# A change to a kernel

A Trainium2 kernel in raw Bass for eight cores. Each change is traced through the code before it is run; then its result is given, and at the end why.

## The inputs

The reference program's inputs, by name, type and shape, before any split over the cores:

~~~text
x: float32 [2, 2048, 512]
ctx_1024: float32 [2, 77, 512]
mask_BxS2_if1: int32 [2, 77]
L0_attn_W_q: float32 [512, 512]
L0_attn_W_k: float32 [512, 512]
L0_attn_W_v: float32 [512, 512]
L0_xattn_Wq: float32 [512, 512]
L0_xattn_Wk: float32 [512, 512]
L0_xattn_Wv: float32 [512, 512]
L0_xattn_Wo: float32 [512, 512]
L0_ffn_w1: float32 [2048, 512]
L0_ffn_b1: float32 [2048]
L0_ffn_w2: float32 [512, 2048]
L0_ffn_b2: float32 [512]
L1_attn_W_q: float32 [512, 512]
L1_attn_W_k: float32 [512, 512]
L1_attn_W_v: float32 [512, 512]
L1_attn_W_o: float32 [512, 512]
L1_attn_beta_param: float32 [16]
L1_xattn_w_sim: float32 [1536]
L1_xattn_b_sim: float32 [1]
L1_xattn_W_qv: float32 [2048, 512]
L1_xattn_b_qv: float32 [512]
L1_ffn_ln_scale: float32 [512]
L1_ffn_ln_bias: float32 [512]
L1_ffn_attn_w: float32 [512, 512]
L1_ffn_attn_b: float32 [512]
L1_ffn_gate_w: float32 [8, 512]
L1_ffn_w1: float32 [8, 512, 2048]
L1_ffn_b1: float32 [8, 2048]
L1_ffn_w2: float32 [8, 2048, 512]
L1_ffn_b2: float32 [8, 512]
L1_ffn_next_w: float32 [512, 512]
L1_ffn_next_b: float32 [512]
~~~

## The kernel

This version passes the check below. Parts that the changes do not touch are left out, as marked.

~~~python
from contextlib import ExitStack
import concourse.bass as bass
from concourse import mybir
F32 = mybir.dt.float32
BF16 = mybir.dt.bfloat16
I32 = mybir.dt.int32
ALU = mybir.AluOpType
ACT = mybir.ActivationFunctionType
AX_X = mybir.AxisListType.X
P = 128
B = 2
CORES = 8
PARTS = CORES // B
S = 2048
D = 512
DC = D // P
TB = S // P
OWN = TB // PARTS
LN_EPS = 1e-5
K = 77
H = 16
DK = D // H
HC = P // DK
NEG = -1e30
CONTEXT_AT = 5
F = 4 * D
# ... lines 27 to 30 left out
def run_stages(eng, stages, n=TB):
    for i in range(n + max(lag for lag, _ in stages)):
        for lag, stage in stages:
            if 0 <= i - lag < n:
                stage(i - lag, (i - lag) % 2)
def reached(eng, sem, t, k=1, per=1):
    eng.wait_ge(sem, t * per + k)
def freed(eng, sem, t, k=1, per=1, back=2, n=TB):
    t = min(t - back, n - 1)
    if t >= 0:
        eng.wait_ge(sem, t * per + k)
# ... lines 42 to 47 left out
class Phase:
# ... lines 49 to 52 left out
    def sb(self, name, shape, dt=F32):
        return self.ctx.enter_context(self.nc.sbuf_tensor(f"{self.name}_{name}", shape, dt))
    def banks(self, n=8):
        return self.ctx.enter_context(self.nc.psum_tensor(f"{self.name}_banks", [P, n, 512], F32))
# ... lines 57 to 63 left out
def l0_attention(nc, d, x, own, store, q_hat, gf, x0, ffn, ffn_raw, ffn_in, ident, ones, minus_half, consts):
    with ExitStack() as ctx:
        ph = Phase(nc, ctx, "a0")
# ... lines 67 to 92 left out
        ps = ph.banks()
        psT, psG = ps[:, 0], ps[:, 7]
# ... lines 95 to 116 left out
        block = ctx.enter_context(nc.Block())
# ... lines 118 to 141 left out
        def _(pool):
            nc.gpsimd.memset(acc, 0.0).then_inc(acc_zero, 1)
            nc.gpsimd.memset(x0.keys[:], 0.0).then_inc(keys_zero, 1)
# ... lines 145 to 173 left out
        def _(dve):
            def normalise(t, p):
# ... lines 176 to 217 left out
        def _(act):
            for j in range(3):
                act.dma_start(w[:, j], d["w_a0"][:, j]).then_inc(w_in[j], 16)
            def high_weights(t, p):
                for j in ((0,), (1, 2))[t] if t < 2 else ():
                    act.wait_ge(w_in[j], 16)
                    nc.scalar.copy(wh[:, j], w[:, j]).then_inc(wh_ready, 1)
            def high_x(t, p):
                reached(act, xnT_psum, t)
                freed(act, proj, t, 3, 3)
                nc.scalar.copy(xh[:, p].rearrange("p c t -> p (c t)"), psT).then_inc(xh_ready, 1)
            def square_sums(t, p):
# ... lines 230 to 238 left out
                nc.scalar.copy(v_sb[:, p, :], psV(p)).then_inc(act_qkv, 1)
            def context(t, p):
                if t == CONTEXT_AT:
                    act.wait_ge(k_psum, 1)
                    act.wait_ge(keys_zero, 1)
                    for g in range(HC):
                        r = slice(g * DK, (g + 1) * DK)
                        nc.scalar.activation(x0.keys[r, :, g * K:(g + 1) * K],
                                             psG[r, 0:DC * K].rearrange("p (j k) -> p j k", j=DC),
                                             ACT.Copy, scale=float(DK) ** -0.5).then_inc(k_kept, 1)
                if t == CONTEXT_AT + 1:
                    act.wait_ge(v_psum, 1)
                    nc.scalar.copy(x0.values[:].rearrange("k h n -> k (h n)"), psG[0:K]).then_inc(v_kept, 1)
                for n, (raw, arrived) in enumerate(((wq_raw, x0_in[0]), (wo_raw, x0_in[3]))):
                    if t == CONTEXT_AT + 2 + n:
                        act.wait_ge(arrived, 16)
                        nc.scalar.copy(x0.wh[:, n], raw).then_inc(wqo_high, 1)
            run_stages(act, [(1, high_x), (0, high_weights), (2, square_sums), (2, context)])
        @block.tensor
        def _(pe):
# ... lines 259 to 277 left out
            def context(t, p):
# ... lines 279 to 286 left out
                if t == CONTEXT_AT + 1:
                    pe.wait_ge(x0_in[2], 16)
                    pe.wait_ge(k_kept, HC)
# ... lines 290 to 299 left out
        self.keys = ph.sb("keys", [P, DC, HC * K])
        self.values = ph.sb("values", [K, H, DK])
# ... lines 302 to 313 left out
def l0_cross_attention(nc, d, x, q_hat, gf, x0, ffn, ident, identb, ones, minus_half, eps, consts):
    with ExitStack() as ctx:
        ph = Phase(nc, ctx, "x0")
# ... lines 317 to 321 left out
        qT = ph.sb("qT", [P, 2, DC, P])
# ... lines 323 to 329 left out
        inv = ph.sb("inv", [P, 2, H])
        pT = ph.sb("pT", [K, 2, HC, P])
        ah = ph.sb("ah", [P, 2, DC, P], BF16)
        al = ph.sb("al", [P, 2, DC, P], BF16)
        sums = ph.sb("sums", [P, 2, 4])
# ... lines 335 to 342 left out
        ps = ph.banks()
        psT, psQ, psV, psY = ps[:, 0], ps[:, 1], ps[:, 6], ps[:, 7]
        psS = lambda j: ps[:, 2 + j % 2, 0:HC * K].rearrange("t (n k) -> t n k", n=HC)
        psW = psY[:, 0:2]
        psP = lambda g: ps[0:K, 4 + g % 2]
# ... lines 348 to 359 left out
        block = ctx.enter_context(nc.Block())
# ... lines 361 to 388 left out
        def _(dve):
            def statistics(t, p):
# ... lines 391 to 399 left out
            def normalise(t, p):
# ... lines 401 to 404 left out
            def low_xn(t, p):
# ... lines 406 to 409 left out
            def tops(chunks):
                def stage(t, p):
                    for j in chunks:
                        reached(dve, scores, t, j + 1, DC)
                        freed(dve, exp_ready, t, j + 1, DC)
                        nc.vector.tensor_reduce(ntop[:, p, j * HC:(j + 1) * HC], psS(j), AX_X, ALU.max,
                                                negate=True).then_inc(top_ready, 1)
                return stage
            def divide(half):
                def stage(t, p):
                    heads = slice(half * H // 2, (half + 1) * H // 2)
                    reached(dve, exp_ready, t, 2 * half + 2, DC)
                    nc.vector.reciprocal(inv[:, p, heads], total[:, p, heads]).then_inc(inv_ready, 1)
# ... lines 423 to 427 left out
            def low_a(t, p):
# ... lines 429 to 432 left out
            def residual(t, p):
                reached(dve, y_psum, t)
                nc.vector.tensor_tensor(x[:, t], psY, x[:, t], ALU.add).then_inc(x_added, 1)
            def weight_means(t, p):
                if t == MEAN_AT - 1:
                    dve.wait_ge(summed, FFN_CHUNKS)
                    nc.vector.tensor_reduce(sum1[:], sums[:], AX_X, ALU.add).then_inc(sum_ready, 1)
                if t == MEAN_AT:
                    dve.wait_ge(sum_psum, 1)
                    nc.vector.tensor_scalar(mean[:], psW, 1.0 / (D * F), 1e-5, ALU.mult, ALU.max).then_inc(mean_ready, 1)
# ... lines 443 to 494 left out
        def _(act):
            def keep_qT(t, p):
                reached(act, qT_psum, t)
                freed(act, scores, t, DC, DC)
                nc.scalar.copy(qT[:, p].rearrange(flat), psQ).then_inc(qT_ready, 1)
            def exponentials(chunks):
# ... lines 501 to 511 left out
            def high_xn(t, p):
                reached(act, xnT_psum, t)
                freed(act, qT_psum, t)
                nc.scalar.copy(xh[:, p].rearrange(flat), psT).then_inc(xh_ready, 1)
            def keep_pT(chunks):
                def stage(t, p):
                    for g in chunks:
# ... lines 519 to 523 left out
                        nc.scalar.copy(pT[:, g % 2].rearrange("k n t -> k (n t)"), psP(g)).then_inc(pT_ready, 1)
                return stage
            def high_a(t, p):
                reached(act, attnT_psum, t)
                freed(act, y_psum, t)
                nc.scalar.copy(ah[:, p].rearrange(flat), psV).then_inc(ah_ready, 1)
            def weight_sums(t, p):
                for u in range(2 * t, min(2 * t + 2, FFN_CHUNKS)):
# ... lines 532 to 534 left out
                    nc.scalar.activation(ffn.ternary(0), ffn.raw(u), ACT.Abs,
                                         accum_out=sums[:, u // 4, u % 4:u % 4 + 1]).then_inc(summed, 1)
# ... lines 537 to 542 left out
        def _(pe):
            def turn_xn(t, p):
# ... lines 545 to 558 left out
            def queries(t, p):
# ... lines 560 to 608 left out
            def weight_sum(t, p):
                if t == MEAN_AT:
                    pe.wait_ge(sum_ready, 1)
                    pe.wait_ge(x_added, MEAN_AT - 4)
# ... lines 613 to 618 left out
        self.first = ph.sb("first", [P, 2, F], BF16)
# ... lines 620 to 633 left out
def l0_ffn(nc, d, x, ffn, inf, attn_in, ident, identb, ones, minus_half, eps, consts):
    with ExitStack() as ctx:
        ph = Phase(nc, ctx, "f0")
# ... lines 637 to 639 left out
        ps = ph.banks()
# ... lines 641 to 656 left out
        psT = ps[:, 0, 0:D // 2].bitcast(BF16)
        psH = lambda n: ps[:, 1 + n]
        psU = [ps[:, 5 + n].bitcast(BF16) for n in range(2)]
# ... lines 660 to 667 left out
        block = ctx.enter_context(nc.Block())
# ... lines 669 to 671 left out
        def _(sp):
# ... lines 673 to 676 left out
            sp.dma_start(inf.beta[:], d["beta"]).then_inc(inf.loaded, 16)
            sp.dma_start(inf.mine[:], d["mine"]).then_inc(inf.loaded, 16)
        @block.gpsimd
        def _(pool):
            nc.gpsimd.memset(inv_f[:], 1.0 / F).then_inc(made, 1)
# ... lines 682 to 712 left out
            def clear(t, p):
                if t == 0:
# ... lines 715 to 717 left out
                    for s in range(2):
                        pool.wait_ge(causal_made, 1 + s)
                        half = inf.causal[s * SEG:(s + 1) * SEG]
                        nc.gpsimd.affine_select(out=half, in_=half, compare_op=ALU.is_ge, fill=NEG, base=0,
                                                pattern=[[-1, SEG]], channel_multiplier=1).then_inc(causal_made, 1)
# ... lines 723 to 730 left out
        def _(dve):
            def statistics(t, p):
# ... lines 733 to 738 left out
            def normalise(t, p):
# ... lines 740 to 794 left out
            def residual(t, p):
                reached(dve, y_psum, t)
                reached(dve, b2_added, t)
                nc.vector.scalar_tensor_tensor(out=x[:, t], in0=psY, scalar=sh[:, p:p + 1], in1=x[:, t],
                                               op0=ALU.mult, op1=ALU.add).then_inc(x_added, 1)
            run_stages(dve, [(1, late(normalise)), (1, late(top_x)), (3, bound_h), (3, inverse_h), (3, scale_h), (2, bias),
                             (0, late(statistics)), (1, late(bound_x)), (0, late(mean_and_variance)), (1, late(quantise)),
                             (2, top_h),
                             (4, residual)])
        @block.scalar
        def _(act):
            def keep_qxT(t, p):
                reached(act, qxT_psum, t)
                freed(act, h_psum, t, 4, 4)
                nc.scalar.copy(qxT[:, p].rearrange("p c t -> p (c t)"), psT).then_inc(qxT_ready, 1)
            def keep_qhT(t, p):
                freed(act, y_psum, t)
                for n in range(2):
                    reached(act, qhT_psum, t, n + 1, 2)
                    nc.scalar.copy(qhT[:, p, 8 * n:8 * n + 8].rearrange("p c t -> p (c t)"), psU[n]).then_inc(qhT_ready, 1)
# ... lines 815 to 830 left out
            run_stages(act, [(3, scale_h), (2, gelu), (1, late(integers_of_x)), (2, square), (1, keep_qxT), (3, keep_qhT)])
        @block.tensor
        def _(pe):
            def turn_x(t, p):
# ... lines 835 to 837 left out
                freed(pe, qxT_ready, t, back=1)
                for c in range(DC):
                    mm = nc.tensor.transpose(psT[:, c * P:(c + 1) * P], tile[:, c * P:(c + 1) * P], identb[:])
                mm.then_inc(qxT_psum, 1)
            def turn_h(t, p):
                reached(pe, qh_ready, t)
                for n in range(2):
                    freed(pe, qhT_ready, t, n + 1, 2, back=1)
                    for c in range(8):
                        mm = nc.tensor.transpose(psU[n][:, c * P:(c + 1) * P],
                                                 qh[:, p, (8 * n + c) * P:(8 * n + c + 1) * P], identb[:])
                    mm.then_inc(qhT_psum, 1)
            def up(t, p):
                reached(pe, qxT_ready, t)
                for n in range(4):
                    freed(pe, h_biased, t, n + 1, 4, back=1)
# ... lines 854 to 857 left out
            def down(t, p):
                freed(pe, x_added, t, back=1)
# ... lines 860 to 864 left out
            run_stages(pe, [(2, up), (4, down), (1, turn_x), (3, turn_h)])
SEG = 64
class Infini:
    def __init__(self, ph, store, raw, raw_in):
        self.raw, self.raw_in = raw, raw_in
        self.wh = ph.sb("wh", [P, 4, DC, D], BF16)
        self.wl = ph.sb("wl", [P, 4, DC, D], BF16)
        self.beta = ph.sb("beta", [P, H])
# ... lines 873 to 882 stand in the diff
        self.store = store
    def room(self, u):
        return self.store[:, u * F:(u + 1) * F]
class Late:
    def __init__(self, ph, inf, ffn):
        self.ctxT = ph.sb("ctxT", [P, DC, K])
# ... lines 889 to 901 left out
        self.w2h, self.w2l = (ffn.first[:, n].rearrange("p (c n) -> p c n", c=DC) for n in range(2))
# ... lines 903 to 909 left out
def l1_attention(nc, d, x, own, inf, late, ident, identb, ones, minus_half, eps, consts):
    with ExitStack() as ctx:
        ph = Phase(nc, ctx, "a1")
        wh, wl, kdiag, vpair, memory, vd = inf.wh, inf.wl, inf.kdiag, inf.vpair, inf.memory, inf.vd
        beta, rest, causal, mine = inf.beta, inf.rest, inf.causal, inf.mine
        WQ, WK, WV, WO = range(4)
        score = inf.room(0).rearrange("p (b n k) -> p b n k", b=2, n=H)
        expo, relu = (inf.room(1)[:, n * 2 * D:(n + 1) * 2 * D].rearrange("p (w c s t) -> p w c s t", w=2, c=DC, s=2)
                      for n in range(2))
        pT = inf.room(2)[:, 0:2 * D].rearrange("p (g n t) -> p g n t", g=2, n=4)
        sk = inf.room(2)[:, 2 * D:4 * D].rearrange("p (b n) -> p b n", b=2)
# ... lines 921 to 929 left out
        mask = ph.sb("mask", [P, SEG], BF16)
        qT = ph.sb("qT", [P, 2, DC, P])
        skq = ph.sb("skq", [P, 2, DC, 4, SEG])
        v = ph.sb("v", [P, 2, D])
        den = ph.sb("den", [P, 2, H])
        rden = ph.sb("rden", [P, 2, H])
        rden_b = ph.sb("rden_b", [P, 2, H])
        v_prev = ph.sb("v_prev", [P, D])
        picked = ph.sb("picked", [P, D])
        from_memory = ph.sb("from_memory", [P, 2, D])
        top = ph.sb("top", [P, 2, H])
        total = ph.sb("total", [P, 2, H])
        inv = ph.sb("inv", [P, 2, H])
# ... lines 943 to 952 stand in the diff
                 "top_ready shifted e_ready pair_ready total_ready inv_ready invr_ready pT_psum pT_ready pv mixed_ready "
                 "a_ready aT_psum ah_ready al_ready y_psum x_added beta_made picked_ready chosen").split()
        (stats_done, mv_ready, rs_ready, one_made, mask_made, xn_ready, xnT_psum, xh_ready, xl_ready, q_psum, q_expo, q_relu,
         q_read, k_psum, k_expo, k_relu, k_read, v_psum, v_ready, sq_ready, sk_ready, skT_psum, sk_kept, readout,
         den_ready, rden_ready, beta_ready, vprev_ready, vd_ready, fm_ready, u_psum, m_ready, scores,
         top_ready, shifted, e_ready, pair_ready, total_ready, inv_ready, invr_ready, pT_psum, pT_ready, pv, mixed_ready,
         a_ready, aT_psum, ah_ready, al_ready, y_psum, x_added, beta_made, picked_ready,
         chosen) = (ph.sem(n) for n in names)
        block = ctx.enter_context(nc.Block())
# ... lines 962 to 971 stand in the diff
            return lambda t, p: stage() if t == TB - 1 else None
        def each(stage):
            return lambda t, p: stage(t) if t < DC else None
        @block.sync
        def _(sp):
            sp.dma_start(late.ctxT[:], d["ctxT"]).then_inc(late.small_in, 16)
# ... lines 978 to 985 left out
        @block.gpsimd
        def _(pool):
# ... lines 988 to 994 left out
            def layernorm_scale(t, p):
# ... lines 996 to 1001 left out
                for n, (to, a, b, op) in enumerate(steps):
# ... lines 1003 to 1005 left out
            def choose(t, p):
# ... lines 1007 to 1010 left out
                reached(pool, x_added, t)
# ... lines 1012 to 1022 left out
            run_stages(pool, [(0, layernorm_scale), (4, once(low_context)), (6, each(low_w2)),
                              (6, choose)])
        @block.vector
        def _(dve):
# ... lines 1027 to 1038 left out
            def statistics(t, p):
# ... lines 1040 to 1044 left out
            def low_xn(t, p):
# ... lines 1046 to 1048 left out
                nc.vector.tensor_tensor(xl[:, p].rearrange(flat), psT, xh[:, p].rearrange(flat),
                                        ALU.subtract).then_inc(xl_ready, 1)
            def low_a(t, p):
# ... lines 1052 to 1054 left out
                nc.vector.tensor_tensor(al[:, p].rearrange(flat), psT, ah[:, p].rearrange(flat),
                                        ALU.subtract).then_inc(al_ready, 1)
            def sigma_q(t, p):
                reached(dve, q_relu, t)
                freed(dve, readout, t, 2, 2)
                for s in range(2):
                    nc.vector.scalar_tensor_tensor(out=skq[:, p, :, 3 * s], in0=expo[:, 0, :, s], scalar=1.0,
                                                   in1=relu[:, 0, :, s], op0=ALU.min, op1=ALU.add).then_inc(sq_ready, 1)
            def sigma_k(t, p):
                reached(dve, k_relu, t)
                freed(dve, skT_psum, t)
                nc.vector.scalar_tensor_tensor(out=skq[:, p, :, 1:3], in0=expo[:, 1], scalar=1.0, in1=relu[:, 1],
                                               op0=ALU.min, op1=ALU.add).then_inc(sk_ready, 1)
            def read_memory(s):
# ... lines 1069 to 1080 stand in the diff
                    reached(dve, vprev_ready, t, s + 1, 2)
# ... lines 1082 to 1106 stand in the diff
                nc.vector.tensor_tensor(score[:, p], masked, top[:, p].unsqueeze(2).to_broadcast([P, H, SEG]),
                                        ALU.subtract).then_inc(shifted, 1)
            def sums(t, p):
                reached(dve, e_ready, t)
                nc.vector.tensor_reduce(total[:, p], score[:, p], AX_X, ALU.add).then_inc(total_ready, 1)
# ... lines 1112 to 1118 stand in the diff
                freed(dve, aT_psum, t)
                nc.vector.tensor_tensor(heads(a[:, p]), heads(psP), inv_r[:, p].unsqueeze(2).to_broadcast([P, H, DK]),
                                        ALU.mult).then_inc(mixed_ready, 1)
                reached(dve, mixed_ready, t)
                reached(dve, fm_ready, t, 2, 2)
                nc.vector.tensor_tensor(a[:, p], a[:, p], from_memory[:, p], ALU.add).then_inc(a_ready, 1)
            def choose_last():
                k = OWN - 1
                dve.wait_ge(x_added, TB)
                dve.wait_ge(chosen, TB - 1)
                nc.vector.scalar_tensor_tensor(out=own[:, k], in0=x[:, TB - 1], scalar=mine[:, PARTS - 1:PARTS],
                                               in1=own[:, k], op0=ALU.mult, op1=ALU.add)
# ... lines 1131 to 1138 stand in the diff
        def _(act):
            flat = "p c t -> p (c t)"
            halves = "p (c s t) -> p c s t"
            def normalise(t, p):
                reached(act, rs_ready, t, 4, 4)
                freed(act, xnT_psum, t)
                nc.scalar.activation(xn[:, p, :], x[:, t], ACT.Identity, scale=rs[:, p, 1:2],
                                     bias=rs[:, p, 3:4]).then_inc(xn_ready, 1)
            def high_xn(t, p):
                reached(act, xnT_psum, t)
                freed(act, v_psum, t)
                nc.scalar.copy(xh[:, p].rearrange(flat), psT).then_inc(xh_ready, 1)
            def high_a(t, p):
                reached(act, aT_psum, t)
                freed(act, y_psum, t)
                nc.scalar.copy(ah[:, p].rearrange(flat), psT).then_inc(ah_ready, 1)
            def keep_sk(t, p):
                reached(act, skT_psum, t)
                freed(act, u_psum, t, 2, 2)
                nc.scalar.copy(sk[:, p], psT).then_inc(sk_kept, 1)
            def keep_pT(t, p):
                for g in range(2):
                    reached(act, pT_psum, t, g + 1, 2)
                    nc.scalar.copy(pT[:, g].rearrange(flat), psS[:, g * 512:(g + 1) * 512]).then_inc(pT_ready, 1)
            def keep_q(t, p):
                reached(act, q_psum, t)
                freed(act, sq_ready, t, 2, 2, back=1)
                view = psA.rearrange(halves, c=DC, s=2)
                nc.scalar.activation(expo[:, 0], view, ACT.Exp).then_inc(q_expo, 1)
                nc.scalar.activation(relu[:, 0], view, ACT.Relu).then_inc(q_relu, 1)
                freed(act, scores, t)
                nc.scalar.activation(qT[:, p].rearrange(flat), psA, ACT.Copy, scale=float(DK) ** -0.5).then_inc(q_read, 1)
            def keep_k(t, p):
                reached(act, k_psum, t)
                freed(act, sk_ready, t, back=1)
# ... lines 1174 to 1183 stand in the diff
                freed(act, vd_ready, t, 2, 2)
                for s in range(2):
                    for n in range(2):
                        nc.scalar.copy(vpair[n * SEG:(n + 1) * SEG, p, s, :, n * DK:(n + 1) * DK],
                                       psA[rows[s]].rearrange("t (j n k) -> t n j k", n=2, k=DK)[:, n]).then_inc(pair_ready, 1)
                nc.scalar.copy(v[:, p], psA).then_inc(v_ready, 1)
            def exponentials(t, p):
                reached(act, shifted, t)
                nc.scalar.activation(score[:, p], score[:, p], ACT.Exp).then_inc(e_ready, 1)
            def high_context():
                act.wait_ge(late.g_ready, DC)
                nc.scalar.copy(late.gh[:], late.g[:]).then_inc(late.gh_ready, 1)
            def high_inner(c):
                act.wait_ge(late.inner_in, 16)
                nc.scalar.activation(late.inner_h[:, c], late.raw_inner[:, c], ACT.Copy,
                                     scale=late.norm[:, 0, c:c + 1]).then_inc(late.inner_high, 1)
            def high_w2(c):
                act.wait_ge(late.w2_in, 16)
                nc.scalar.copy(late.w2h[:, c], late.raw_w[:, c]).then_inc(late.w2_high, 1)
            act.wait_ge(inf.loaded, 32)
# ... lines 1204 to 1211 stand in the diff
            def turn_a(t, p):
                reached(pe, a_ready, t)
                freed(pe, sk_kept, t, back=-2)
                freed(pe, al_ready, t, back=1)
                for c in range(DC):
                    mm = nc.tensor.transpose(psT[:, c * P:(c + 1) * P], a[:, p, c * P:(c + 1) * P], ident[:])
                mm.then_inc(aT_psum, 1)
            def turn_xn(t, p):
                reached(pe, xn_ready, t)
                freed(pe, al_ready, t, back=4)
                freed(pe, sk_kept, t, back=2)
                freed(pe, xl_ready, t, back=1)
                for c in range(DC):
                    mm = nc.tensor.transpose(psT[:, c * P:(c + 1) * P], xn[:, p, c * P:(c + 1) * P], ident[:])
                mm.then_inc(xnT_psum, 1)
            def turn_sk(t, p):
                reached(pe, sk_ready, t)
                freed(pe, xl_ready, t, back=-1)
                freed(pe, al_ready, t, back=3)
                freed(pe, sk_kept, t, back=1)
                for c in range(DC):
                    mm = nc.tensor.transpose(psT[:, c * P:(c + 1) * P], skq[:, p, c, 1:3], ident[:])
                mm.then_inc(skT_psum, 1)
            def read_memory(s):
# ... lines 1236 to 1247 stand in the diff
                def stage(t, p):
                    r = rows[s]
                    reached(pe, sk_kept, t)
                    reached(pe, vd_ready, t, s + 1, 2)
# ... lines 1252 to 1258 stand in the diff
            def out_projection(t, p):
                reached(pe, al_ready, t)
                freed(pe, k_read, t, 4, 4, back=-3)
                passes = [(ah, wh), (al, wh), (ah, wl)]
                for n, (s, w) in enumerate(passes):
                    for c in range(DC):
                        mm = nc.tensor.matmul(psB, s[:, p, c, :], w[:, WO, c, :], start=n + c == 0,
                                              stop=n == 2 and c == DC - 1)
                mm.then_inc(y_psum, 1)
            def turned_projection(bank, weight, t, p):
                for j in range(DC):
                    for n, (w, s) in enumerate([(wh, xh), (wh, xl), (wl, xh)]):
# ... lines 1271 to 1274 left out
            def queries(t, p):
                reached(pe, xl_ready, t)
                freed(pe, v_ready, t, back=1)
                turned_projection(psA, WQ, t, p).then_inc(q_psum, 1)
            def keys(t, p):
                freed(pe, x_added, t, back=4)
                freed(pe, k_read, t, 4, 4, back=1)
                turned_projection(psB, WK, t, p).then_inc(k_psum, 1)
            def values(t, p):
                reached(pe, q_read, t)
                for n, (s, w) in enumerate([(xh, wh), (xl, wh), (xh, wl)]):
                    for c in range(DC):
                        mm = nc.tensor.matmul(psA, s[:, p, c, :], w[:, WV, c, :], start=n + c == 0,
                                              stop=n == 2 and c == DC - 1)
                mm.then_inc(v_psum, 1)
            def local_scores(t, p):
                reached(pe, k_read, t, 4, 4)
                freed(pe, pT_ready, t, 2, 2, back=1)
                if t == 0:
                    pe.wait_ge(mask_made, 1)
                for b in range(2):
# ... lines 1296 to 1304 stand in the diff
                pairs = score[:, p].rearrange("t (j n) k -> t j (n k)", n=2)
                for g in range(2):
                    for n in range(4):
                        mm = nc.tensor.transpose(psS[:, (4 * g + n) * P:(4 * g + n + 1) * P], pairs[:, 4 * g + n], ident[:])
                    mm.then_inc(pT_psum, 1)
            def attend(t, p):
                reached(pe, pair_ready, t, 4, 4)
# ... lines 1312 to 1324 stand in the diff
        eng.wait_ge(sem, value)
E = 8
LE = E // PARTS
UNITS = LE * FC
TE = TB // E
TN = TE * P
RING = 4
FIRST = 2
def l1_context_and_ffn(nc, d, x, own, out, stored, inf, late, ident, ones, minus_half, eps, consts):
# ... lines 1334 to 1337 left out
    with ExitStack() as ctx:
        ph = Phase(nc, ctx, "l1")
        raw = inf.store[:, 0:2 * F].rearrange("p (r n) -> p r n", r=RING)
# ... lines 1341 to 1356 left out
        weights = ph.sb("weights", [P, TB, DK])
# ... lines 1358 to 1362 left out
        inv = ph.sb("inv", [P, OWN])
        probs = ph.sb("probs", [P, 2, K])
        pT = ph.sb("pT", [K, OWN, P])
# ... lines 1366 to 1375 left out
        wc, sums = x[:, 12:14], x[:, 14]
# ... lines 1377 to 1381 left out
        ps = ph.banks()
        psT, psS, psH, psP, psM = (lambda p: ps[:, p]), ps[:, 2, 0:K], ps[:, 3], ps[0:K, 7, 0:P], ps[:, 3]
        psC = ps[:, 3, 0:DC]
        psW, psR, psB = ps[0:K, 4], ps[:, 5, 0:K], ps[:, 5, P:P + DC]
        psY, psX = (lambda k: ps[:, 4 + k]), (lambda p: ps[:, 2 + p])
        psU, psE, psN = (lambda u: ps[:, u % 2, 0:TN]), (lambda j: ps[:, 4 + j, 0:TN]), (lambda n: ps[:, 2 + n % 2])
# ... lines 1388 to 1396 left out
        (inv_ready, probs_ready, pT_psum, pT_ready, hq_psum, xf_ready, z_ready, zh_ready, zl_ready, z_used, b_added,
# ... lines 1398 to 1404 left out
        (wh_ready, wl_ready, h_psum, gelu_done, hh_ready, hl_ready, used, eh_ready, el_ready, n_psum, biased,
         last_ready, x_added) = (ph.sem(n) for n in (
# ... lines 1407 to 1426 left out
        def own_freed(eng, sem, k, n=1, per=1, back=2):
            freed(eng, sem, k, n, per, back, OWN)
# ... lines 1429 to 1431 left out
        block = ctx.enter_context(nc.Block())
        @block.sync
        def _(sp):
# ... lines 1435 to 1448 left out
            for t in range(OWN):
                sp.wait_ge(x_added, t + 1)
# ... lines 1451 to 1453 left out
        def _(pool):
# ... lines 1455 to 1508 left out
            for t in range(OWN):
                pool.wait_ge(last_ready, t + 1)
                tt(own[:, t], own[:, t], last[:, t % 2], ALU.add).then_inc(x_added, 1)
        @block.vector
        def _(dve):
            def statistics(t, p):
# ... lines 1515 to 1520 left out
            def low_xn(t, p):
# ... lines 1522 to 1525 left out
            def tops(t, p):
                reached(dve, sim_psum, t)
                nc.vector.tensor_reduce(ntop[:, t:t + 1], psS, AX_X, ALU.max, negate=True).then_inc(top_ready, 1)
            def common_row():
                dve.wait_ge(late.crow_psum, 1)
                nc.vector.tensor_scalar(late.crow[:], psR, late.bsim[:], None, ALU.add).then_inc(late.crow_ready, 1)
            def inner_bias():
                dve.wait_ge(late.bias_psum, DC)
                nc.vector.tensor_tensor(late.inner_bias[:], psB, late.attn_bias[:], ALU.add).then_inc(late.bias_ready, 1)
# ... lines 1535 to 1559 left out
            def divide(k, p):
                reached(dve, exp_ready, k)
                nc.vector.reciprocal(inv[:, k:k + 1], total[:, k:k + 1]).then_inc(inv_ready, 1)
                reached(dve, inv_ready, k)
                own_freed(dve, pT_psum, k)
                nc.vector.tensor_scalar(probs[:, p], expo[:, k], inv[:, k:k + 1], None, ALU.mult).then_inc(probs_ready, 1)
# ... lines 1566 to 1597 left out
            def low_a(k, p):
# ... lines 1599 to 1638 left out
        def _(act):
            def high_next(c):
                if c == 0:
                    act.wait_ge(next_in, 16)
                nc.scalar.copy(next_h[:, c], next_raw[:, c]).then_inc(next_high, 1)
            def high_weights(g):
# ... lines 1645 to 1647 left out
                nc.scalar.copy(wh[:, r].rearrange("p w c t -> p (w c t)"), raw[:, r]).then_inc(wh_ready, 1)
            def normalise(t, p):
# ... lines 1650 to 1652 left out
            def high_xn(t, p):
                reached(act, xnT_psum, t)
                freed(act, sim_psum, t, n=N)
                nc.scalar.copy(high(t, p).rearrange(flat), psT(p)).then_inc(xh_ready, 1)
            def exponentials(k, p):
# ... lines 1658 to 1664 left out
            def keep_context():
                act.wait_ge(late.cw_psum, 1)
                nc.scalar.copy(late.cw1, psW).then_inc(late.cw_kept, 1)
            def keep_sums():
                act.wait_ge(mean_psum, 1)
                nc.scalar.copy(sums, psM).then_inc(sums_ready, 1)
            def mean_weights():
                for c in range(DC):
                    act.wait_ge(wc_ready, c + 1)
                    nc.scalar.copy(wch[:, c], wc[:, c % 2]).then_inc(wch_ready, 1)
            def keep_pT(k, p):
                reached(act, pT_psum, k)
                nc.scalar.copy(pT[:, k], psP).then_inc(pT_ready, 1)
            def high_z(k, p):
                reached(act, z_ready, k)
                own_freed(act, z_used, k)
                nc.scalar.copy(zh[:, p].rearrange(flat), z[:, p]).then_inc(zh_ready, 1)
            def high_xs(k, p):
                reached(act, xsT_psum, k)
                own_freed(act, a_psum, k)
                nc.scalar.copy(xsh[:, p].rearrange(flat), psT(p)).then_inc(xsh_ready, 1)
            def high_a(k, p):
# ... lines 1687 to 1703 left out
            for g in range(UNITS):
# ... lines 1705 to 1711 left out
                nc.scalar.activation(hid[:, g % 2], psU(g), ACT.Gelu, bias=b1[:, e, f:f + 1]).then_inc(gelu_done, 1)
                act.wait_ge(gelu_done, g + 1)
                at_least(act, used, g - 1)
                nc.scalar.copy(hh[:, g % 2], hid[:, g % 2]).then_inc(hh_ready, 1)
# ... lines 1716 to 1723 left out
        def _(pe):
# ... lines 1725 to 1728 left out
            def turn_xn(t, p):
                reached(pe, xn_ready, t)
                freed(pe, xl_ready, t, n=N)
                turn(psT(p), normal(t)).then_inc(xnT_psum, 1)
# ... lines 1733 to 1775 left out
            def turn_probs(k, p):
                reached(pe, probs_ready, k)
                own_freed(pe, pT_ready, k, back=1)
                nc.tensor.transpose(psP, probs[:, p], ident[:]).then_inc(pT_psum, 1)
# ... lines 1780 to 1788 left out
            def project_context(k, p):
# ... lines 1790 to 1793 left out
                if k == OWN - 1:
                    pe.wait_ge(pT_ready, OWN)
# ... lines 1796 to 1807 left out
            def turn_xs(k, p):
                reached(pe, xs_ready, k)
                own_freed(pe, xsl_ready, k)
                turn(psT(p), xs[:, k]).then_inc(xsT_psum, 1)
# ... lines 1812 to 1867 left out
def build(nc, d, out):
    with ExitStack() as ctx:
        ph = Phase(nc, ctx, "all")
# ... lines 1871 to 1893 left out
        with ExitStack() as ctx2:
            ph = Phase(nc, ctx2, "store")
            store = ph.sb("store", [P, 2 * 4 * F])
# ... lines 1897 to 1913 left out
def layouts(i, core):
# ... lines 1915 to 1919 left out
    def rows(v):
# ... lines 1921 to 1964 left out
~~~

## The check

Each version is built for the chip and then run in the instruction-level simulator with its race detector on. The run must end, and the outputs must be finite and agree with the reference within bounds. A version can fail by a data race, a semaphore race, a deadlock, NaN or inf, wrong values, a read of memory that it has not written, or a refusal by the build. The simulator fills memory that was never written with NaN and refuses most reads of bytes that still belong to an earlier tile.

## Change 1, to the kernel above

~~~diff
--- before.py
+++ after.py
@@ -873,10 +873,10 @@
         self.rest = ph.sb("rest", [P, H])
         self.mine = ph.sb("mine", [P, PARTS])
         self.causal = ph.sb("causal", [P, SEG])
-        self.memory = ph.sb("memory", [P, DC, HC * (DK + 1)])
+        self.memory = ph.sb("memory", [P, DC, DK + 1])
         self.vd = ph.sb("vd", [P, 2, H, DK + 1])
-        self.kdiag_flat = store[:, 4 * F:6 * F]
-        self.kdiag = self.kdiag_flat.rearrange("p (b c s g t) -> p b c s g t", b=2, c=DC, s=2, g=HC)
+        self.kdiag_flat = store[:, 4 * F:5 * F]
+        self.kdiag = self.kdiag_flat.rearrange("p (b c s g t) -> p b c s g t", b=2, c=DC, s=2, g=2)
         self.vpair_flat = store[:, 3 * F:4 * F]
         self.vpair = self.vpair_flat.rearrange("p (b s j n) -> p b s j n", b=2, s=2, j=H // 2)
         self.loaded = ph.sem("loaded")
@@ -943,10 +943,10 @@
         inv_r = ph.sb("inv_r", [P, 2, H])
         a = ph.sb("a", [P, 2, D])
         ps = ph.banks()
-        psT, psA, psB, psP = ps[:, 0], ps[:, 1], ps[:, 2], ps[:, 5]
-        psS = ps[:, 3:5].rearrange("p b n -> p (b n)")
-        psM = (ps[:, 6:8].rearrange("p b (c n) -> p (b c) n", c=2)[:, :, 0:HC * (DK + 1)]
-               .rearrange("p c (g n) -> p c g n", g=HC))
+        psT, psA, psP, psB = ps[:, 0], ps[:, 1], ps[:, 6], ps[:, 7]
+        psS = ps[:, 2:4].rearrange("p b n -> p (b n)")
+        psR = [ps[:, first:first + HC, 0:DC * (DK + 1)].rearrange("p g (c n) -> p g c n", c=DC) for first in (4, 2)]
+        psU = ps[:, 4, 0:DC * (DK + 1)].rearrange("p (c n) -> p c n", c=DC)
         names = ("stats_done mv_ready rs_ready one_made mask_made xn_ready xnT_psum xh_ready xl_ready q_psum q_expo q_relu "
                  "q_read k_psum k_expo k_relu k_read v_psum v_ready sq_ready sk_ready skT_psum sk_kept readout "
                  "den_ready rden_ready beta_ready vprev_ready vd_ready fm_ready u_psum m_ready scores "
@@ -962,10 +962,10 @@
         rows = [slice(0, SEG), slice(SEG, P)]
         def heads(ap):
             return ap.rearrange("t (n k) -> t n k", k=DK)
-        def by_chunk(ap):
-            return ap.rearrange("t (c n k) -> t c n k", c=DC, k=DK)
+        def by_group(ap):
+            return ap.rearrange("t (c g k) -> t g c k", c=DC, k=DK)
         def for_each(ap):
-            return ap.rearrange("t (c n) -> t c n", c=DC).unsqueeze(3).to_broadcast([SEG, DC, HC, DK])
+            return ap.rearrange("t (g c) -> t g c", c=DC).unsqueeze(3).to_broadcast([SEG, HC, DC, DK])
         def once(stage):
             return lambda t, p: stage() if t == 0 else None
         def finish(stage):
@@ -1069,12 +1069,12 @@
                 def stage(t, p):
                     here, k_rows, q_rows = rows[s], rows[1 - s], rows[s]
                     reached(dve, readout, t, s + 1, 2)
-                    flat_den = den[:, s].rearrange("p (c n) -> p c n", c=DC)
-                    nc.vector.tensor_scalar(flat_den, psM[:, :, :, DK], 1e-6, None, ALU.add).then_inc(den_ready, 1)
+                    flat_den = den[:, s].rearrange("p (g c) -> p g c", c=DC)
+                    nc.vector.tensor_scalar(flat_den, psR[s][:, :, :, DK], 1e-6, None, ALU.add).then_inc(den_ready, 1)
                     reached(dve, den_ready, t, s + 1, 2)
                     nc.vector.reciprocal(rden[:, s], den[:, s]).then_inc(rden_ready, 1)
                     reached(dve, rden_ready, t, s + 1, 2)
-                    nc.vector.tensor_tensor(by_chunk(v_prev[here]), psM[k_rows, :, :, 0:DK], for_each(rden[k_rows, s]),
+                    nc.vector.tensor_tensor(by_group(v_prev[here]), psR[s][k_rows, :, :, 0:DK], for_each(rden[k_rows, s]),
                                             ALU.mult).then_inc(vprev_ready, 1)
                     if t == 0:
                         dve.wait_ge(beta_made, 2)
@@ -1082,25 +1082,25 @@
                     reached(dve, v_ready, t)
                     nc.vector.tensor_tensor(vd[here, p, :, 0:DK], heads(v[here, p]), heads(v_prev[here]),
                                             ALU.subtract).then_inc(vd_ready, 1)
-                    nc.vector.tensor_tensor(rden_b[q_rows, s], rden[q_rows, s], beta[q_rows], ALU.mult).then_inc(beta_ready, 1)
+                    nc.vector.tensor_tensor(rden_b[q_rows, s].rearrange("t (g c) -> t g c", c=DC),
+                                            rden[q_rows, s].rearrange("t (g c) -> t g c", c=DC),
+                                            beta[q_rows].rearrange("t (c g) -> t g c", c=DC), ALU.mult).then_inc(beta_ready, 1)
                     reached(dve, beta_ready, t, s + 1, 2)
                     freed(dve, a_ready, t)
-                    nc.vector.tensor_tensor(by_chunk(from_memory[here, p]), psM[q_rows, :, :, 0:DK],
+                    nc.vector.tensor_tensor(by_group(from_memory[here, p]), psR[s][q_rows, :, :, 0:DK],
                                             for_each(rden_b[q_rows, s]), ALU.mult).then_inc(fm_ready, 1)
                 return stage
             def remember(s):
                 def stage(t, p):
                     reached(dve, u_psum, t, s + 1, 2)
-                    for g in range(HC):
-                        r = slice(g * DK, (g + 1) * DK)
-                        block = memory[r].rearrange("p c (g n) -> p c g n", g=HC)[:, :, g]
-                        nc.vector.tensor_tensor(block, psM[r, :, g], block, ALU.add).then_inc(m_ready, 1)
+                    nc.vector.tensor_tensor(memory[:], psU, memory[:], ALU.add).then_inc(m_ready, 1)
                 return stage
-            def shift(t, p):
+            masked = psS.rearrange("t (n k) -> t n k", n=H)
+            def tops(t, p):
                 reached(dve, scores, t)
                 freed(dve, shifted, t)
-                masked = psS.rearrange("t (n k) -> t n k", n=H)
                 nc.vector.tensor_reduce(top[:, p], masked, AX_X, ALU.max).then_inc(top_ready, 1)
+            def shift(t, p):
                 reached(dve, top_ready, t)
                 freed(dve, total_ready, t)
                 freed(dve, pT_psum, t, 2, 2)
@@ -1112,7 +1112,10 @@
                 reached(dve, total_ready, t)
                 nc.vector.reciprocal(inv[:, p], total[:, p]).then_inc(inv_ready, 1)
                 reached(dve, inv_ready, t)
-                nc.vector.tensor_tensor(inv_r[:, p], inv[:, p], rest[:], ALU.mult).then_inc(invr_ready, 1)
+                by_chunk = "p (c r n) -> p c r n"
+                nc.vector.tensor_tensor(inv_r[:, p].rearrange(by_chunk, c=DC, n=2),
+                                        inv[:, p].rearrange("p (r c n) -> p c r n", c=DC, n=2),
+                                        rest[:].rearrange(by_chunk, c=DC, n=2), ALU.mult).then_inc(invr_ready, 1)
             def combine(t, p):
                 reached(dve, invr_ready, t)
                 reached(dve, pv, t)
@@ -1131,8 +1134,8 @@
             def residual(t, p):
                 reached(dve, y_psum, t)
                 nc.vector.tensor_tensor(x[:, t], psB, x[:, t], ALU.add).then_inc(x_added, 1)
-            run_stages(dve, [(4, shift), (3, read_memory(0)), (5, low_a), (4, sums), (3, remember(0)), (2, sigma_q),
-                             (1, low_xn), (0, statistics), (4, combine), (3, read_memory(1)), (2, sigma_k),
+            run_stages(dve, [(4, tops), (3, read_memory(0)), (4, shift), (5, low_a), (3, remember(0)), (2, sigma_q),
+                             (4, sums), (1, low_xn), (0, statistics), (2, sigma_k), (3, read_memory(1)), (4, combine),
                              (5, residual), (3, remember(1)), (1, once(context_weights)),
                              (10, each(low_inner)), (6, finish(choose_last))])
         @block.scalar
@@ -1174,10 +1177,11 @@
                 view = psB.rearrange(halves, c=DC, s=2)
                 nc.scalar.activation(expo[:, 1], view, ACT.Exp).then_inc(k_expo, 1)
                 nc.scalar.activation(relu[:, 1], view, ACT.Relu).then_inc(k_relu, 1)
+            def spread_k(t, p):
                 freed(act, scores, t)
                 for g in range(HC):
                     r = slice(g * DK, (g + 1) * DK)
-                    nc.scalar.copy(kdiag[r, p, :, :, g], psB[r].rearrange(halves, c=DC, s=2)).then_inc(k_read, 1)
+                    nc.scalar.copy(kdiag[r, p, :, :, g % 2], psB[r].rearrange(halves, c=DC, s=2)).then_inc(k_read, 1)
             def keep_v(t, p):
                 reached(act, v_psum, t)
                 freed(act, pv, t)
@@ -1204,8 +1208,8 @@
             nc.scalar.activation(beta[:], beta[:], ACT.Sigmoid).then_inc(beta_made, 1)
             act.wait_ge(beta_made, 1)
             nc.scalar.activation(rest[:], beta[:], ACT.Copy, scale=-1.0, bias=1.0).then_inc(beta_made, 1)
-            run_stages(act, [(3, keep_sk), (5, high_a), (4, exponentials), (2, keep_q), (4, keep_pT), (1, high_xn),
-                             (2, keep_k), (2, keep_v), (0, normalise), (3, once(high_context)), (5, each(high_w2)),
+            run_stages(act, [(3, keep_sk), (5, high_a), (2, keep_q), (4, exponentials), (2, keep_k), (1, high_xn),
+                             (4, keep_pT), (2, spread_k), (2, keep_v), (0, normalise), (3, once(high_context)), (5, each(high_w2)),
                              (9, each(high_inner))])
         @block.tensor
         def _(pe):
@@ -1236,12 +1240,16 @@
                 def stage(t, p):
                     reached(pe, sq_ready, t, 2, 2)
                     if s == 0:
-                        freed(pe, m_ready, t, 2 * HC, 2 * HC, back=1)
+                        freed(pe, m_ready, t, 2, 2, back=1)
+                        freed(pe, mixed_ready, t)
+                        freed(pe, x_added, t, back=3)
                     else:
-                        reached(pe, m_ready, t, HC, 2 * HC)
+                        reached(pe, m_ready, t, 1, 2)
                     for c in range(DC):
-                        mm = nc.tensor.matmul(psM[:, c].rearrange("p g n -> p (g n)"),
-                                              skq[:, p, c, 2 * s:2 * s + 2], memory[:, c], start=True, stop=True)
+                        for g in range(HC):
+                            r = slice(g * DK, (g + 1) * DK)
+                            mm = nc.tensor.matmul(psR[s][:, g, c], skq[r, p, c, 2 * s:2 * s + 2], memory[r, c],
+                                                  start=True, stop=True)
                     mm.then_inc(readout, 1)
                 return stage
             def sum_update(s):
@@ -1252,7 +1260,7 @@
                     reached(pe, fm_ready, t, s + 1, 2)
                     for h in range(H):
                         c, g = divmod(h, HC)
-                        mm = nc.tensor.matmul(psM[g * DK:(g + 1) * DK, c, g], sk[r, p, h * DK:(h + 1) * DK],
+                        mm = nc.tensor.matmul(psU[g * DK:(g + 1) * DK, c], sk[r, p, h * DK:(h + 1) * DK],
                                               vd[r, p, h], start=True, stop=True)
                     mm.then_inc(u_psum, 1)
                 return stage
@@ -1296,9 +1304,10 @@
                     nc.tensor.matmul(psS[:, b * 512:(b + 1) * 512], identb[:],
                                      mask[:].unsqueeze(1).to_broadcast([P, H // 2, SEG]), start=True, stop=False)
                 for c in range(DC):
-                    for s in range(2):
-                        mm = nc.tensor.matmul(psS[rows[s], c * HC * SEG:(c + 1) * HC * SEG], qT[:, p, c, rows[s]],
-                                              kdiag[:, p, c, s], start=False, stop=c % 2 == 1)
+                    for half, r in enumerate(rows):
+                        for s in range(2):
+                            mm = nc.tensor.matmul(psS[rows[s], (half * DC + c) * P:(half * DC + c + 1) * P],
+                                                  qT[r, p, c, rows[s]], kdiag[r, p, c, s], start=False, stop=c == DC - 1)
                 mm.then_inc(scores, 1)
             def turn_probs(t, p):
                 reached(pe, e_ready, t)
@@ -1312,13 +1321,14 @@
                 freed(pe, mixed_ready, t, back=1)
                 for g in range(2):
                     reached(pe, pT_ready, t, g + 1, 2)
-                    for j in range(4 * g, 4 * g + 4):
+                    for c in range(DC):
+                        j = 2 * c + g
                         for s in range(2):
-                            mm = nc.tensor.matmul(psP[rows[s], j * 2 * DK:(j + 1) * 2 * DK], pT[:, g, j % 4, rows[s]],
+                            mm = nc.tensor.matmul(psP[rows[s], j * 2 * DK:(j + 1) * 2 * DK], pT[:, g, c, rows[s]],
                                                   vpair[:, p, s, j], start=True, stop=True)
                 mm.then_inc(pv, 1)
-            run_stages(pe, [(3, turn_sk), (3, read_memory(0)), (5, turn_a), (2, queries), (4, turn_probs), (1, turn_xn),
-                            (3, sum_update(0)), (2, keys), (4, attend), (3, read_memory(1)), (2, values),
+            run_stages(pe, [(3, turn_sk), (3, read_memory(0)), (5, turn_a), (2, queries), (3, sum_update(0)), (2, keys),
+                            (1, turn_xn), (4, turn_probs), (2, values), (3, read_memory(1)), (4, attend),
                             (5, out_projection), (3, sum_update(1)), (3, local_scores)])
 def at_least(eng, sem, value):
     if value > 0:
~~~

### Trace

1. The hunks in order.
- Infini: `memory` becomes [P, DC, DK+1] = [128,4,33]. `kdiag_flat` shrinks to `store[:, 4*F:5*F]`, and the g axis goes to 2.
- a1 banks: psT 0, psA 1, psP 6, psB 7, psS banks 2-3. `psR` uses HC = 4 banks from 4 (s=0) and from 2 (s=1). psU is bank 4.
- Helpers: `by_chunk` becomes `by_group`; `for_each` takes (g c).
- DVE read_memory reads `psR[s]`, and den, rden and rden_b are in (g c) order.
- remember is one add from psU, with one `m_ready` per call; tops and shift are split.
- Sums: `inv_r` is permuted from (r c n) to (c r n).
- DVE order changes.
- ACT: spread_k is split from keep_k and writes `g % 2`; the ACT order changes.
- PE read_memory: 16 matmuls with K=32 and new waits. sum_update goes to psU.
- local_scores: 64-row halves. attend: j = 2*c + g. The PE order changes.

2. Shapes. kdiag is 2*4*2*2*64 = 2048 = F columns, which matches the slice. Memory is read as `memory[r, c]` [32,33] against `skq[r, p, c, 2*s:2*s+2]` [32,128], so the output is [128,33] at `psR[s][:, g, c]`. Each bank holds 4*33 = 132 columns, below 512. The update has 16 heads, `c, g = divmod(h, 4)`, and puts [32,33] at partitions 32g, chunk c of psU. `memory[:]` is [128,4,33], the same as psU. The add has one PSUM input, which is legal.

3. Row tiles. Could the K=32 matmuls of different g collide? The Trainium skill says that PE writes from different row tiles of one tiling mode into one bank and quadrant at the same time raise an error. Here g picks the bank: for s=0, g=0..3 go to 4,5,6,7; for s=1, to 2,3,4,5. In local_scores, half 0 covers columns 0..511 (bank 2) and half 1 covers 512..1023 (bank 3), so each 64-row tile has its own bank. The mask matmul for b starts each bank with `start=True`, and later ones add with `start=False`. These are distinct.

4. Head order. Score block half*4+c, sub-block n, holds head 4c+2*half+n, since kdiag puts group g in rows 32g at column g%2 and the other entries rest on the clearing of kdiag. That clearing is left out. turn_probs puts block 4g+n in pT[:, g, n], and attend uses `pT[:, g, c]` with pair j = 2c+g, which is heads 4c+2g and 4c+2g+1. `inv_r` gets (c r n) from (r c n), so it is in head order. beta goes through `"t (c g) -> t g c"`, matching den's (g c). v_prev is written through `by_group` at c, g. Values agree.

5. Write out iteration i with t = i-3. PE: turn_sk(t), rm0(t), turn_a(t-2), queries(t+1), su0(t), keys(t+1), turn_xn(t+2), turn_probs(t-1), values(t+1), rm1(t), attend(t-1), out_projection(t-2), su1(t), local_scores(t). ACT: keep_sk(t), high_a(t-2), keep_q(t+1), exponentials(t-1), keep_k(t+1), high_xn(t+2), keep_pT(t-1), spread_k(t+1), keep_v(t+1). DVE: tops(t-1), rm0(t), shift(t-1), low_a(t-2), rem0(t), sigma_q(t+1), sums(t-1), and so on.

6. Does rm0(t) overwrite anything live in banks 4-7? Bank 4, psU of t-1: `freed(pe, m_ready, t, 2, 2, back=1)` gives m_ready >= 2t. Bank 5: the s=1 readout of t-1 was read before fm_ready 2(t-1)+2, for which su1(t-1) waited. Bank 6: attend(t-2) is read by combine, and `freed(pe, mixed_ready, t)` waits for t-1. Bank 7: out_projection(t-3) is covered by `freed(pe, x_added, t, back=3)`. keys(t), also in bank 7, is covered by local_scores(t-1+1), whose `reached(pe, k_read, t, 4, 4)` came an iteration earlier. At t=5 these values are 10, 4 and 3. Covered.

7. The next users of those banks. keys(t+1) writes bank 7 after su0(t), which waits `reached(pe, fm_ready, t, s + 1, 2)`; fm_ready follows the last DVE read of psR[0]. attend(t-1) writes bank 6 later still. su0's bank 4 follows the same wait. These hold.

8. Does rm1(t) overwrite anything live in banks 2-5? Its waits are `reached(pe, sq_ready, t, 2, 2)` and `reached(pe, m_ready, t, 1, 2)`. Bank 4 was read by rem0(t), and bank 5 was read before fm_ready. Banks 2 and 3 are psS. Just before, turn_probs(t-1) transposed the probabilities there, and keep_pT(t-1) on ACT reads `psS[:, g * 512:(g + 1) * 512]`, then increments pT_ready. Which wait places rm1(t) after that read?

9. Take t=1, i=4. turn_probs(0) brings pT_psum to 2. keep_pT(0) copies bank 2 and bank 3 and brings pT_ready to 1, then 2. PE goes on to values(2), which waits for q_read >= 3. On ACT, keep_q(2) sits before keep_pT(0) in the same iteration, so that says nothing about it. rm1(1) waits for sq_ready >= 4 (sigma_q(1), iteration 3) and m_ready >= 3.

10. Could m_ready carry it indirectly? m_ready 3 comes from rem0(1) on DVE, after tops(0), rm0(1) and shift(0). shift waits for pT_psum two tiles back, not for pT_ready. rem0 waits for u_psum from su0(1), which PE issued before turn_probs(0). So m_ready >= 3 can hold before keep_pT(0) begins.

11. Could an earlier PE wait carry it? queries(2) waits for v_ready of tile 1, from the previous ACT iteration; keys(2) waits for k_read of tile 1; turn_probs(0) waits for e_ready 1, and exponentials(0) precedes keep_pT(0). The PE waits on pT_ready are in attend(0), `reached(pe, pT_ready, t, g + 1, 2)`, and local_scores(1), `freed(pe, pT_ready, t, 2, 2, back=1)`. Both come after rm1(1) in the PE list. No path exists. The matmuls of rm1(1) for g=0 and g=1 write columns 0..131 of banks 2 and 3 over all partitions, the bytes keep_pT(0) reads. The same occurs at a middle tile (t=8 against keep_pT(7)) and at t=15 against keep_pT(14).

12. Remaining places. local_scores(t) overwrites banks 2-3 after su1(t) waited for fm_ready 2t+2, so the DVE reads of psR[1] are finished. out_projection(t-2) waits `freed(pe, k_read, t, 4, 4, back=-3)`, that is tile t+1, spread in the same ACT iteration; spread_k needs scores(t-1), already issued. No cycle is seen: keep_pT(t-1) needs only turn_probs(t-1), ahead of rm1 on PE, and combine(t-1) follows DVE rm1(t), whose readout PE issues before attend.

13. Weighing. Shapes, head order, banks 4-7 and progress hold. The one open place is PE read_memory(1) of tile t writing banks 2 and 3 while ACT keep_pT of tile t-1 may still read them, with no semaphore between. Execution time may separate them, but nothing orders them, and the race detector is expected to report it, first at t=1. The forecast is a data race in PSUM.

Verdict before the run: it fails with a data race (chance of passing: 8 in 100).

### Result

The version failed with a data race.

~~~text
PsumBankConflict: PSUM bank conflict (core 0): PE WRITE(a1_banks) and the earlier Activation READ(a1_banks) both use PSUM bank 7, partitions 0-31, and nothing orders them: the earlier instruction is Activation instruction #577 and engine PE is only synchronized with Activation instructions through #576.
Prior Instruction I-9264 : ACT TensorCopy out=[dt.float32@store_store_set+8192:[[16384, 32], [128, 8], [1, 64]]] in=[dt.float32@a1_banks_set+3584:[[4096, 32], [1, 512]]]  update:S[a1_k_read]++1
Current Instruction I-10038 :  PE Matmult out=[dt.float32@a1_banks_set+3584:[[4096, 128], [1, 33]]] in=[dt.float32@store_memory_set+12672:[[132, 32], [1, 33]], dt.float32@a1_skq_set+196608:[[2048, 32], [1, 128]]] start_tensor_calc=True stop_tensor_calc=True tile_size=(32, 128) tile_position=(96, 0) 
~~~

## Trying a fix

The prior instruction is Activation's `spread_k` copy for g=0: it reads bank 7 (+3584), writes kdiag buffer 0 and increments `k_read`. The current one is `read_memory(0)`, g=3, c=0: partition 96 of `memory`, output in bank 4+3=7. The new `psR` put that readout over `psB`.

Step 6 relies on `local_scores(t)`, but its wait for k_read >= 4t+4 ends iteration t+3, after `read_memory(0)` of t. An earlier wait exists only in `out_projection(t-3)`, hence for t >= 3. Tiles 0, 1 and 2 are open; the message fits tile 0. The readout must itself wait for all four copies.

Step 11's race also stands: `read_memory(1)` writes banks 2 and 3 without waiting for `keep_pT(t-1)`. It needs pT_ready >= 2t.

~~~diff
--- before.py
+++ after.py
@@ -1243,7 +1243,9 @@
                         freed(pe, m_ready, t, 2, 2, back=1)
                         freed(pe, mixed_ready, t)
+                        reached(pe, k_read, t, 4, 4)
                         freed(pe, x_added, t, back=3)
                     else:
                         reached(pe, m_ready, t, 1, 2)
+                        freed(pe, pT_ready, t, 2, 2, back=1)
                     for c in range(DC):
                         for g in range(HC):
~~~

Both readouts now follow the last Activation read of their banks. The first wait needs `spread_k(t)`, one iteration earlier; its input `scores(t-2)` is already issued. The second needs `keep_pT(t-1)`, whose inputs `turn_probs(t-1)`, `queries(t+1)`, `keys(t+1)` and `turn_xn(t+2)` all precede `read_memory(1)` on PE, so no cycle appears. No space changes. What remains is a hidden fault in left-out lines, such as the clearing of kdiag or other uses of the resized buffers. Chance of passing: 85 in 100.

The patched version passed the check.

The pass confirms that the patched kernel shows no race and ends; it was not run on a chip. The `k_read` wait cures the reported fault. No run tested the `pT_ready` wait alone, so its need rests on the code. Of the four PE stages named for `keep_pT(t-1)`, only `turn_probs(t-1)` feeds it; the other three feed Activation stages that stand ahead of it in the same iteration. Both waits stand before the whole readout, so the patch gives up overlap in banks 4 to 6 with `spread_k` at tiles 0 to 2, and in banks 4 and 5 with `keep_pT`.

## Why change 1 failed

The rule is from the Trainium skill's PSUM page: a PE write and a ScalarE read of one bank and quadrant at once collide. Before the change `psM` used banks 6-7, and `psB` and `psS` lay in bank 2 and banks 3-4, so no readout touched a bank that ACT was reading. On a chip, an overlap of the two would raise `PSUM_COLLISION`, and the copy would mostly read wrong data; this was not run.

The trace in hindsight. The forecast class came true through another pair than the one in steps 8 to 11. `read_memory(1)` against `keep_pT` is a likely second race by the code, which no run showed alone; the patched version orders it. Step 6 is false in "came an iteration earlier": the previous iteration held `local_scores(t-1)`. Step 13 is false in "banks 4-7 ... hold" and "The one open place". Its expectation that the detector would report the `keep_pT` pair, first at t=1, was not met either. Among the recounted values, 10, 4 and 3 at t=5 stand. Step 4 rested on the left-out clearing of `kdiag`; the patched version's pass supports its values.

To carry over. When a change lets a buffer share PSUM banks with another, list the last reader of every old tenant and find the wait before the new write, checking the first tiles separately, where waits carried by later stages do not exist yet.
